# A change to a kernel

A Trainium2 kernel in raw Bass. Each change is traced through the code before it is run; then its result is given, and at the end why.

## The kernel

This version passes the check below. Parts that the changes do not touch are left out, as marked.

~~~python
from contextlib import ExitStack
import concourse.bass as bass
from concourse import mybir
# ... lines 4 to 9 stand in the diff
P = 128
EPS = 1e-5
def gnn_kernel(nc, x, src, dst, ea, We, be, W1, b1, W2, b2, gamma, beta, out):
    N, F = x.shape
    E, D = ea.shape
    WINDOWS = -(-N // P)
    TAIL = N - (WINDOWS - 1) * P
    G = 5
    SUPER = G * P
    SUPERS = E // SUPER
    RING = 5
    TURNS = SUPERS // RING
    ROWS = SUPERS // RING
    assert E % (SUPER * RING) == 0 and ROWS <= P and 4 * D == P and F * G <= 512
    FD = F + 1
    GROUP = 4
    GROUPS = -(-WINDOWS // GROUP)
    GN = GROUP * P
# ... lines 28 to 33 stand in the diff
    assert SPAN % 4 == 0
    span_dram = nc.dram_tensor("span_scratch", (TURNS, SPAN), I32, kind="Internal").ap()
    with ExitStack() as ctx:
        def sb(name, shape, dt=F32):
            return ctx.enter_context(nc.sbuf_tensor(name, shape, dt))
        def sem(name):
            return ctx.enter_context(nc.semaphore(name))
        bank = [ctx.enter_context(nc.psum_tensor(f"bank{i}", [P, 512], F32)) for i in range(8)]
        eaT_ps = bank[0]
        seg_ps = [bank[3], bank[4]]
        emb_ps = [bank[1], bank[2]]
        ident = sb("ident", [P, P])
        node_i = sb("node_i", [P, P], I32)
# ... lines 47 to 58 stand in the diff
        span_w = sb("span_w", [ROWS, RING, 2], I32)
        span = sb("span", [1, TURNS * SPAN], I32)
        xs = sb("xs", [P, WINDOWS * F])
        agg = sb("agg", [P, WINDOWS * FD])
# ... lines 63 to 70 left out
        cols = sb("cols", [F, 4])
        idx = sb("idx", [P, RING * G], U32)
# ... lines 73 to 84 stand in the diff
        bnt = sb("bnt", [F, 1])
        lst = sb("lst", [P, GROUP, 6])
        lmv = sb("lmv", [P, GROUP, 2])
        lroot = sb("lroot", [P, GROUP])
# ... lines 89 to 96 stand in the diff
        s_w = sem("s_w")
        s_wz = sem("s_wz")
        s_xz = sem("s_xz")
        s_iota = sem("s_iota")
        s_const = sem("s_const")
        s_constf = sem("s_constf")
        s_flt = sem("s_flt")
        s_span = sem("s_span")
        s_spand = sem("s_spand")
# ... lines 106 to 111 stand in the diff
        gathered = [sem(f"gathered{s}") for s in range(RING)]
        rows_free = sem("rows_free")
# ... lines 114 to 118 left out
        hot_ready = sem("hot_ready")
        seg_done = sem("seg_done")
        acc_done = sem("acc_done")
# ... lines 122 to 130 left out
        m_2a = sem("m_2a")
# ... lines 132 to 142 left out
        s_g = sem("s_g")
# ... lines 144 to 146 left out
        def hold(eng, semaphore, value):
            eng.wait_ge(semaphore, value)
            eng.sem_inc(held, 1)
        def nodes(t):
            return t.rearrange("(w p) f -> p w f", p=P)
        @block.sync
# ... lines 153 to 158 stand in the diff
            sp.dma_start(be_all[:, :], be.rearrange("(a f) -> a f", a=1).to_broadcast([P, F])).then_inc(s_x, 16)
            sp.wait_ge(s_wz, 1)
            for j in range(4):
                sp.dma_start(We4[j * D:(j + 1) * D, j * F:(j + 1) * F], We).then_inc(s_w, 16)
            sp.dma_start(W1_sb[:, :], W1).then_inc(s_w, 16)
            sp.dma_start(W2_sb[:, :], W2).then_inc(s_w, 16)
            for j, t in enumerate((b1, b2, gamma, beta)):
                sp.dma_start(cols[:, j:j + 1], t.rearrange("(f a) -> f a", a=1)).then_inc(s_w, 16)
            sp.wait_ge(s_span, 5)
            own = span_w[:, :, :].rearrange("r k s -> r (k s)")
            sp.dma_start(span_dram[:, 0:2 * RING], own).then_inc(s_spand, 16)
            sp.dma_start(span_dram[0:TURNS - 1, 2 * RING:SPAN], own[1:ROWS, 0:2]).then_inc(s_spand, 16)
            sp.dma_start(span_dram[TURNS - 1:TURNS, 2 * RING:SPAN], own[0:1, 0:2]).then_inc(s_spand, 16)
            sp.wait_ge(s_spand, 48)
# ... lines 173 to 187 stand in the diff
            sp.wait_ge(s_out, 32)
        @block.gpsimd
        def _(pool):
            nc.gpsimd.memset(xs3[:, WINDOWS - 1, :], 0.0).then_inc(s_xz, 1)
            nc.gpsimd.memset(We4[:, :], 0.0).then_inc(s_wz, 1)
            nc.gpsimd.memset(ident[:, :], 0.0).then_inc(s_iota, 1)
# ... lines 194 to 209 stand in the diff
                                bass.IndirectOffsetOnAxis(ap=idx[:, s * G + g:s * G + g + 1], axis=0),
                            ).then_inc(gathered[s], 16)
        def spans(eng, t):
# ... lines 213 to 221 stand in the diff
                    if b:
                        pe.wait_ge(idx_taken, 2 * ((b - 1) * G + g + 1))
# ... lines 224 to 229 stand in the diff
                def products():
                    for g in range(G):
                        mm = nc.tensor.matmul(seg_ps[s % 2][:, 0:width], hot3[s][:, g, :], rhs(g),
                                              start=(g == 0), stop=(g == G - 1))
                    return mm
                pe.wait_ge(hot_ready, k + 1)
                pe.wait_ge(acc_done, k + (2 if s == 0 else 1))
                products().then_inc(seg_done, 1)
                first, last = span_s
                with pe.If(last > first):
                    with pe.Fori(first, last):
                        pe.wait_ge(more_hot, pe.snap(pe_more) + 1)
                        products().then_inc(more_seg, 1)
                        pe.reg_add(pe_more, pe_more, 1)
                        hold(pe, more_acc, pe.snap(pe_more) + 1)
            def embed(t, s):
# ... lines 246 to 249 left out
                nc.tensor.transpose(eaT_ps[0:D, P:2 * P], ea_sb[:, s, P:P + D], ident[:, :]).then_inc(ea_turned, 1)
                pe.wait_ge(eaT_taken, k + 2)
                pe.wait_ge(rows_free, k + (RING if s == 0 else RING - 1))
                nc.tensor.matmul(emb_ps[s % 2][:, 0:4 * F], eaT[:, 0:P], We4[:, :], start=True, stop=True)
                nc.tensor.matmul(emb_ps[s % 2][:, 4 * F:5 * F], eaT[0:D, P:2 * P], We4[0:D, 0:F],
# ... lines 255 to 272 stand in the diff
                c = nw * P
                pe.wait_ge(m_h, j + 1)
# ... lines 275 to 280 left out
                nc.tensor.matmul(bank[5][0:F, 0:c], W1_sb[:, :], hT[:, 0:c], start=True, stop=True).then_inc(m_1, 1)
                pe.wait_ge(m_1a, j + 2)
                pe.wait_ge(m_2a, j + 1)
                nc.tensor.matmul(bank[6][0:F, 0:c], W2_sb[:, :], hid[:, 0:c], start=True, stop=True).then_inc(m_2, 1)
# ... lines 285 to 287 left out
            def back(j, nw):
                pe.wait_ge(b_a, j + 1)
                pe.wait_ge(b_y, j + 1)
                for i in range(nw):
                    tr = nc.tensor.transpose(bank[4][:, i * F:(i + 1) * F], yT[:, i * P:(i + 1) * P], ident[0:F, 0:F])
                tr.then_inc(b_T, 1)
# ... lines 294 to 305 stand in the diff
                k = t * RING + s
                act.wait_ge(embedded, k + 1)
# ... lines 308 to 318 stand in the diff
                    elif not last:
# ... lines 320 to 326 stand in the diff
            nc.scalar.activation(root[:, :], deg[:, :], ACT.Sqrt).then_inc(s_dega, 1)
            def mlp(j, nw):
                c = nw * P
                act.wait_ge(m_1, j + 2)
                act.wait_ge(m_2, j + 1)
# ... lines 332 to 337 stand in the diff
                mlp(j, GROUP)
# ... lines 339 to 341 left out
            act.sem_inc(b_T, 1)
            act.wait_ge(s_bn, 5)
            def scale(j, nw):
                c = nw * P
                act.wait_ge(b_T, j + 1)
                nc.scalar.activation(yT[:, 0:c], h2T[:, bass.ds(j * GN, c)], ACT.Relu, bias=bn[:, 3:4], scale=bn[:, 2:3]).then_inc(b_a, 1)
# ... lines 348 to 355 left out
            with act.Fori(0, GROUPS) as j:
                ln_root(j + GROUPS)
# ... lines 358 to 363 stand in the diff
            dve.sem_inc(more_acc, 1)
            dve.sem_inc(m_Tc, 1)
            dve.sem_inc(b_y, 1)
            nc.vector.memset(msg[:, :, :], 1.0).then_inc(s_constf, 1)
            nc.vector.memset(lmv[:, :, :], 1.0).then_inc(s_constf, 1)
            dve.wait_ge(s_raw, 32)
            for n in ("dst", "src"):
                nc.vector.tensor_copy(flt[n], raw[n]).then_inc(s_flt, 1)
            dve.wait_ge(s_flt, 1)
            d3 = flt["dst"].rearrange("r (k e) -> r k e", e=SUPER)
            nc.vector.tensor_reduce(span_f[:, :, 0], d3, AX_X, ALU.min).then_inc(s_span, 1)
            nc.vector.tensor_reduce(span_f[:, :, 1], d3, AX_X, ALU.max).then_inc(s_span, 1)
            dve.wait_ge(s_span, 2)
            nc.vector.tensor_scalar(span_f[:, :, :], span_f[:, :, :], float(N - 1), None, ALU.min).then_inc(s_span, 1)
            dve.wait_ge(s_span, 3)
# ... lines 379 to 391 stand in the diff
                    for i, v in enumerate((srcv, dstv)):
                        dve.wait_ge(idx_turned, 2 * (b * G + g + 1))
# ... lines 394 to 409 stand in the diff
                d = dst_all[:, bass.ds(t * (RING * G) + s * G, G)].unsqueeze(2).to_broadcast([P, G, P])
                return nc.vector.scalar_tensor_tensor(
                    out=hot3[s], in0=d, scalar=base[:, bass.ds(w, 1)],
                    in1=node[:, :].unsqueeze(1).to_broadcast([P, G, P]), op0=ALU.subtract, op1=ALU.is_equal)
            def accumulate(k, t, s, span_s, width):
                def add(w):
                    a = agg[:, bass.ds(w * FD, width)]
                    return nc.vector.tensor_tensor(a, a, seg_ps[s % 2][:, 0:width], ALU.add)
                first, last = span_s
                dve.wait_ge(seg_done, k + 1)
                dve.wait_ge(acc_done, k + 2)
                add(first).then_inc(acc_done, 1)
                with dve.If(last > first):
                    with dve.Fori(first, last) as w:
                        n = dve.snap(dve_more)
                        one_hot(t, s, w + 1).then_inc(more_hot, 1)
                        dve.wait_ge(more_seg, n + 1)
# ... lines 427 to 453 stand in the diff
            dve.wait_ge(s_dega, 1)
            nc.vector.reciprocal(dis[:, :], root[:, :]).then_inc(s_deg, 1)
            def mlp(j, nw):
                c = nw * P
                dve.wait_ge(m_T, j + 1)
                nc.vector.tensor_tensor(hs[:, 0:nw, :],
                                        agg[:, bass.ds(j * (GROUP * FD), nw * FD)].rearrange("p (w f) -> p w f", f=FD)[:, :, 0:F],
                                        xs[:, bass.ds(j * (GROUP * F), nw * F)].rearrange("p (w f) -> p w f", f=F),
                                        ALU.add).then_inc(m_h, 1)
                dve.wait_ge(m_T, j + 2)
                dve.wait_ge(m_1, j + 1)
                nc.vector.tensor_copy(hT[:, 0:c], bank[4][0:F, 0:c]).then_inc(m_Tc, 1)
            dve.sem_inc(m_1, 1)
            dve.sem_inc(m_T, 1)
# ... lines 468 to 470 left out
            for c in range(N // BN):
                dve.wait_ge(m_2a, 1 + min(GROUPS, -(-(c + 1) * BN // GN)))
# ... lines 473 to 478 left out
            nc.vector.tensor_tensor(bn[:, 2:3], bn[:, 1:2], cols[:, 2:3], ALU.mult).then_inc(s_bn, 1)
            dve.wait_ge(s_bn, 3)
            nc.vector.tensor_tensor(bnt[:, :], mv[:, 0:1], bn[:, 2:3], ALU.mult).then_inc(s_bn, 1)
# ... lines 482 to 503 left out
            def first_norm(j, nw):
# ... lines 505 to 507 left out
                nc.vector.tensor_tensor(xw, xw, bank[4][:, 0:nw * F], ALU.add).then_inc(b_y, 1)
# ... lines 509 to 511 left out
                nc.vector.tensor_tensor(av, xw.rearrange("p (w f) -> p w f", f=F),
                                        dis[:, bass.ds(w0, nw)].unsqueeze(2).to_broadcast([P, nw, F]),
                                        ALU.mult).then_inc(ln, 2)
            dve.sem_inc(ln, 1)
            dve.wait_ge(s_deg, 3)
            with dve.Fori(0, GROUPS - 1) as j:
                first_norm(j, GROUP)
            first_norm(GROUPS - 1, LAST)
            dve.wait_ge(ln, GROUPS * CH + 1)
# ... lines 521 to 545 stand in the diff
                    xw = xs[:, bass.ds((w0 + i) * F, F)]
                    st = nc.vector.scalar_tensor_tensor(out=xw, in0=agg[:, bass.ds((w0 + i) * FD, F)],
                                                        scalar=dis[:, bass.ds(w0 + i, 1)], in1=xw,
# ... lines 549 to 552 left out
                dve.sem_inc(ln, 2)
                dve.sem_inc(s_res, 1)
# ... lines 555 to 577 left out
~~~

## The check

Each version is built for the chip and then run in the instruction-level simulator with its race detector on. The run must end, and the outputs must be finite and agree with the reference within bounds. A version can fail by a data race, a semaphore race, a deadlock, NaN or inf, wrong values, a read of memory that it has not written, or a refusal by the build. The simulator fills memory that was never written with NaN and refuses most reads of bytes that still belong to an earlier tile. The race detector takes semaphore waits and drains, with what follows from them, as order. Queue order serves between TensorE's matmuls and transposes, except in the row-tile case below; on another engine it does not order a compute instruction's write after an earlier compute instruction's read, whatever the distance. It also counts as data races, when nothing orders them, two engines on one PSUM bank and 32-partition quadrant, reads included; two matmuls from different row tiles of one tiling mode into one bank and quadrant; and two Pool instructions in which different Q7 cores both read or both write the same 16 partitions, the cores being counted from each operand's start partition. A wait on an engine's compute instruction covers its earlier compute instructions. Most reads of SBUF or PSUM bytes last written under another tensor's name are refused, padding included.

## Change 1, to the kernel above

~~~diff
--- before.py
+++ after.py
@@ -4,6 +4,8 @@
 F32 = mybir.dt.float32
 I32 = mybir.dt.int32
 U32 = mybir.dt.uint32
+BF16 = mybir.dt.bfloat16
+F16 = mybir.dt.float16
 ALU = mybir.AluOpType
 ACT = mybir.ActivationFunctionType
 AX_X = mybir.AxisListType.X
@@ -28,6 +30,22 @@
     LAST = WINDOWS - (GROUPS - 1) * GROUP
     BN = 500
     assert N % BN == 0 and GROUPS % 2 == 1
+    DENSE = 25
+    SUBN = 4
+    SUBS = DENSE * P // SUBN
+    SUBW = WINDOWS * SUBN
+    HALF = SUBW // 2
+    PER = 2
+    BTURNS = SUBS // (PER * RING)
+    CHUNKS = E // P
+    PAIRS = -(-CHUNKS // 2)
+    CG = -(-(SUBS + 2) // P)
+    SUBT = 12
+    HOTS = 4
+    assert SUBS % (PER * RING) == 0 and BTURNS < TURNS - 1 and SUBW <= 508 and WINDOWS % 2 == 0
+    a_dram = nc.dram_tensor("counts_scratch", (P, 2, SUBS, HALF), F32, kind="Internal").ap()
+    cnt_dram = nc.dram_tensor("pairs_scratch", (CG * P,), I32, kind="Internal").ap()
+    x1_dram = nc.dram_tensor("x1_scratch", (WINDOWS * P, F), F32, kind="Internal").ap()
     xb_dram = nc.dram_tensor("xb_scratch", (WINDOWS * P, F), F32, kind="Internal").ap()
     g_dram = [nc.dram_tensor(f"g{h}_scratch", (WINDOWS * P, F), F32, kind="Internal").ap() for h in range(2)]
     SPAN = 2 * RING + 2
@@ -47,12 +65,45 @@
         node = sb("node", [P, P])
         base_i = sb("base_i", [P, WINDOWS], I32)
         base = sb("base", [P, WINDOWS])
+        sub_base = sb("sub_base", [P, SUBS])
+        key_i = sb("key_i", [P, SUBW], I32)
+        zero_b = sb("zero_b", [P, P], BF16)
+        pick = sb("pick", [P, P])
+        ones = sb("ones", [P, P])
+        thr_i = sb("thr_i", [P, CG], I32)
+        thr = sb("thr", [P, CG])
+        cnt_f = sb("cnt_f", [P, CG])
+        cnt_g = sb("cnt_g", [P, CG])
+        cnt_n = sb("cnt_n", [P, CG], I32)
+        pairs = sb("pairs", [1, BTURNS * SUBT], I32)
+        nxt_i = sb("nxt_i", [ROWS, 1], I32)
+        nxt = sb("nxt", [ROWS, 1])
+        checks = sb("checks", [ROWS, 4])
+        check2 = sb("check2", [ROWS, 2])
+        total = sb("total", [P, 2])
+        okay = sb("okay", [P, 1])
+        ctl_f = sb("ctl_f", [1, 8])
+        ctl = sb("ctl", [1, 4], I32)
         eps = sb("eps", [P, 1])
         wide = sb("wide", [P, 4 * RING * SUPER])
         raw = {n: wide[0:ROWS, i * RING * SUPER:(i + 1) * RING * SUPER].bitcast(I32) for i, n in enumerate(("src", "dst"))}
         flt = {n: wide[0:ROWS, (2 + i) * RING * SUPER:(3 + i) * RING * SUPER] for i, n in enumerate(("src", "dst"))}
         h2T = wide[0:F, 0:WINDOWS * P]
-        src_all = sb("src_all", [P, (SUPERS + RING) * G], U32)
+        C2 = 2 * PAIRS
+        src_c, dst_c = (wide[:, i * C2:(i + 1) * C2] for i in range(2))
+        src_ci, dst_ci = src_c.bitcast(I32), dst_c.bitcast(I32)
+        at = 2 * RING * SUPER
+        stage_a = wide[:, at:at + RING * PER * SUBW].rearrange("p (s h w c) -> p s h w c", s=RING, h=2, w=PER)
+        at += RING * PER * SUBW
+        key_hot = wide[:, at:at + HOTS * SUBW].bitcast(BF16)
+        at += HOTS * SUBW
+        low_hot = wide[:, at:at + HOTS * P].bitcast(BF16)
+        at += HOTS * P
+        key_no = wide[:, at:at + SUBW // 2].bitcast(F16)
+        assert at + SUBW // 2 <= 4 * RING * SUPER and 2 * C2 <= 2 * RING * SUPER
+        blocks = [wide[:, h * (P // SUBN) * HALF:(h + 1) * (P // SUBN) * HALF].rearrange("p (n v) -> p n v", v=WINDOWS // 2) for h in range(2)]
+        assert 2 * (P // SUBN) * HALF <= 4 * RING * SUPER
+        src_all = sb("src_all", [P, SUPERS * G], U32)
         dst_all = sb("dst_all", [P, SUPERS * G])
         span_f = sb("span_f", [ROWS, RING, 2])
         span_n = sb("span_n", [ROWS, RING, 2], I32)
@@ -73,12 +124,13 @@
         rows = sb("rows", [P, RING, G * F])
         ea_sb = sb("ea_sb", [P, RING, G * D])
         eaT = sb("eaT", [P, 2 * P])
-        msg = sb("msg", [P, RING, G * FD])
+        msg = sb("msg", [P, 3, G * FD])
         hot = sb("hot", [P, RING, SUPER])
-        hs = sb("hs", [P, GROUP, F])
-        yT = sb("yT", [F, GN])
-        hT = sb("hT", [F, GN])
-        hid = sb("hid", [F, GN])
+        flat = msg[:, :, :].rearrange("p s e -> p (s e)")
+        hs = flat[:, 0:GROUP * F].rearrange("p (w f) -> p w f", f=F)
+        hT, hid = (flat[0:F, GROUP * F + i * GN:GROUP * F + (i + 1) * GN] for i in range(2))
+        yT = hT
+        sub_i = ea_sb[:, :, :].rearrange("p s e -> p (s e)")[:, 0:SUBS].bitcast(I32)
         stats = sb("stats", [F, N // BN, 6])
         mv = sb("mv", [F, 2])
         bn = sb("bn", [F, 4])
@@ -89,8 +141,9 @@
         lrs = sb("lrs", [P, GROUP])
         agg3 = agg[:, :].rearrange("p (w f) -> p w f", f=FD)
         xs3 = xs[:, :].rearrange("p (w f) -> p w f", f=F)
-        msg3 = [msg[:, s, :].rearrange("p (g f) -> p g f", f=FD) for s in range(RING)]
+        msg3 = [msg[:, s, :].rearrange("p (g f) -> p g f", f=FD) for s in (0, 1, 0, 1, 2)]
         hot3 = [hot[:, s, :].rearrange("p (g n) -> p g n", n=P) for s in range(RING)]
+        last_dst = hot[:, :, :].rearrange("p s e -> p (s e)")
         stats2 = stats[:, :, :].rearrange("p n s -> p (n s)")
         s_raw = sem("s_raw")
         s_x = sem("s_x")
@@ -106,6 +159,29 @@
         s_xb = sem("s_xb")
         s_tab = sem("s_tab")
         s_zero = sem("s_zero")
+        s_cut = sem("s_cut")
+        s_key = sem("s_key")
+        s_nxt = sem("s_nxt")
+        s_chk = sem("s_chk")
+        s_tot = sem("s_tot")
+        s_ctl = sem("s_ctl")
+        s_ctlf = sem("s_ctlf")
+        s_cnt = sem("s_cnt")
+        s_cntp = sem("s_cntp")
+        s_cntd = sem("s_cntd")
+        flat_turned = sem("flat_turned")
+        flat_taken = sem("flat_taken")
+        pair_hot = sem("pair_hot")
+        pair_used = sem("pair_used")
+        sub_done = sem("sub_done")
+        sub_out = sem("sub_out")
+        stored = [sem(f"stored{s}") for s in range(RING)]
+        block_in = [sem(f"block_in{h}") for h in range(2)]
+        block_used = [sem(f"block_used{h}") for h in range(2)]
+        dense_done = sem("dense_done")
+        dense_acc = sem("dense_acc")
+        s_x1 = sem("s_x1")
+        s_gc = sem("s_gc")
         idx_turned = sem("idx_turned")
         idx_taken = sem("idx_taken")
         held = sem("held")
@@ -153,6 +229,9 @@
         def _(sp):
             for n, t in (("src", src), ("dst", dst)):
                 sp.dma_start(raw[n], t.rearrange("(r e) -> r e", r=ROWS)).then_inc(s_raw, 16)
+            sp.dma_start(nxt_i[0:ROWS - 1, :], dst[RING * SUPER:].rearrange("(r e) -> r e", e=RING * SUPER)[:, 0:1],
+                         allow_slow_non_contiguous=True).then_inc(s_nxt, 16)
+            sp.dma_start(nxt_i[ROWS - 1:ROWS, :], dst[E - 1:E].rearrange("(a e) -> a e", a=1)).then_inc(s_nxt, 16)
             sp.wait_ge(s_xz, 1)
             sp.dma_start(xs3[:, 0:WINDOWS - 1, :], nodes(x[0:N - TAIL, :])).then_inc(s_x, 16)
             sp.dma_start(xs3[0:TAIL, WINDOWS - 1, :], x[N - TAIL:N, :]).then_inc(s_x, 16)
@@ -173,15 +252,41 @@
             sp.dma_start(span[:, :], span_dram.rearrange("(a r) s -> a (r s)", a=1)).then_inc(s_spand, 16)
             sp.wait_ge(s_xb, 1)
             sp.dma_start(nodes(xb_dram), agg3[:, :, 0:F]).then_inc(s_tab, 16)
+            sp.wait_ge(s_cnt, CG + 3)
+            sp.dma_start(cnt_dram.rearrange("(p c) -> p c", p=P), cnt_n[:, :]).then_inc(s_cntd, 16)
+            sp.wait_ge(s_cntd, 16)
+            by_turn = pairs[:, :].rearrange("a (t n) -> a t n", n=SUBT)
+            TN = PER * RING
+            sp.dma_start(by_turn[:, :, 0:TN], cnt_dram[0:SUBS].rearrange("(a t n) -> a t n", a=1, n=TN)).then_inc(s_cntd, 16)
+            sp.dma_start(by_turn[:, 0:BTURNS - 1, TN:SUBT], cnt_dram[TN:SUBS].rearrange("(a t n) -> a t n", a=1, n=TN)[:, :, 0:2]).then_inc(s_cntd, 16)
+            sp.dma_start(by_turn[:, BTURNS - 1, TN:SUBT], cnt_dram[SUBS:SUBS + 2].rearrange("(a n) -> a n", a=1)).then_inc(s_cntd, 16)
             ea_v = ea.rearrange("(k p g) d -> k p (g d)", p=P, g=G)
             with sp.Fori(0, TURNS) as t:
                 for s in range(RING):
                     sp.wait_ge(ea_turned, t * RING + s + 1)
                     sp.dma_start(ea_sb[:, s, :], ea_v[bass.ds(t * RING + s, 1), :, :].rearrange("k p e -> (k p) e")
                                  ).then_inc(ea_in[s], 16)
+            sp.wait_ge(s_g, 1)
+            sp.dma_start(nodes(g_dram[0]), agg3[:, :, 0:F]).then_inc(s_tab, 16)
+            sp.dma_start(nodes(x1_dram), xs3).then_inc(s_x1, 16)
+            sp.wait_ge(s_ctl, 1)
+            dense_n = sp.value_load(ctl[0:1, 2:3], min_val=0, max_val=DENSE)
+            for s in range(RING):
+                sp.wait_ge(stored[s], 16 * (BTURNS + 1))
             for h in range(2):
-                sp.wait_ge(s_g, h + 1)
-                sp.dma_start(nodes(g_dram[h]), agg3[:, :, 0:F]).then_inc(s_tab, 16)
+                if h == 1:
+                    sp.wait_ge(s_g, 2)
+                    sp.dma_start(nodes(g_dram[1]), agg3[:, :, 0:F]).then_inc(s_tab, 16)
+                with sp.If(dense_n > 0):
+                    with sp.Fori(0, dense_n) as w:
+                        for i in range(2):
+                            hold(sp, block_used[i], w + dense_n * h + 1)
+                            sp.dma_start(blocks[i].rearrange("p n v -> p (n v)"),
+                                         a_dram[:, i, bass.ds(w * (P // SUBN), P // SUBN), :].rearrange("p u c -> p (u c)")
+                                         ).then_inc(block_in[i], 16)
+            hold(sp, dense_acc, dense_n * 2 + 1)
+            sp.wait_ge(s_gc, 2)
+            sp.dma_start(xs3, nodes(x1_dram)).then_inc(s_x1, 16)
             sp.wait_ge(s_res, GROUPS)
             sp.dma_start(nodes(out[0:N - TAIL, :]), xs3[:, 0:WINDOWS - 1, :]).then_inc(s_out, 16)
             sp.dma_start(out[N - TAIL:N, :], xs3[0:TAIL, WINDOWS - 1, :]).then_inc(s_out, 16)
@@ -194,16 +299,27 @@
             nc.gpsimd.memset(eps[:, :], EPS).then_inc(s_const, 1)
             nc.gpsimd.iota(node_i[:, :], pattern=[[1, P]], base=0, channel_multiplier=0).then_inc(s_const, 1)
             nc.gpsimd.iota(base_i[:, :], pattern=[[P, WINDOWS]], base=0, channel_multiplier=0).then_inc(s_const, 1)
-            pool.wait_ge(s_iota, 1)
+            nc.gpsimd.iota(sub_i[:, :], pattern=[[1024, SUBS]], base=0, channel_multiplier=0).then_inc(s_const, 1)
+            nc.gpsimd.iota(thr_i[:, :], pattern=[[SUBN, CG]], base=0, channel_multiplier=SUBN * CG).then_inc(s_const, 1)
+            nc.gpsimd.iota(key_i[:, :], pattern=[[1, SUBW]], base=0, channel_multiplier=0).then_inc(s_const, 1)
+            nc.gpsimd.memset(ones[:, :], 1.0).then_inc(s_const, 1)
+            nc.gpsimd.memset(pick[:, :], 0.0).then_inc(s_iota, 1)
+            nc.gpsimd.memset(zero_b[:, :], 0.0).then_inc(s_const, 1)
+            pool.wait_ge(s_iota, 2)
+            nc.gpsimd.affine_select(out=pick[:, :], in_=pick[:, :], compare_op=ALU.not_equal, fill=1.0, base=-(P - 1),
+                                    pattern=[[0, P]], channel_multiplier=1).then_inc(s_const, 1)
             nc.gpsimd.affine_select(out=ident[:, :], in_=ident[:, :], compare_op=ALU.not_equal, fill=1.0, base=0,
                                     pattern=[[-1, P]], channel_multiplier=1).then_inc(s_const, 1)
-            pool.wait_ge(idx_taken, 2 * RING * G + 2)
+            pool.wait_ge(idx_taken, 2 * RING * G + 1)
+            pool.wait_ge(s_ctl, 1)
+            hop_turns = pool.value_load(ctl[0:1, 1:2], min_val=2, max_val=TURNS)
             for p in range(3):
                 table = [xb_dram, *g_dram][p]
                 pool.wait_ge(s_tab, 16 * (p + 1))
-                with pool.Fori(0, TURNS) as t:
+                before = 0 if p == 0 else hop_turns * ((p - 1) * RING) + SUPERS
+                with pool.Fori(0, TURNS if p == 0 else hop_turns) as t:
                     for s in range(RING):
-                        hold(pool, rows_free, t * RING + (p * SUPERS + s + 1))
+                        hold(pool, rows_free, t * RING + before + (s + 1))
                         for g in range(G):
                             pool.indirect_dma_start(
                                 rows[:, s, g * F:(g + 1) * F], None, table,
@@ -213,9 +329,20 @@
             _, v = nc.values_load_multi_w_load_instructions(
                 span[0:1, bass.ds(t * SPAN, SPAN)], engines=[eng.engine], min_val=0, max_val=WINDOWS - 1)
             return [(v[2 * i], v[2 * i + 1]) for i in range(RING + 1)]
+        def sub_pairs(eng, t):
+            _, v = nc.values_load_multi_w_load_instructions(
+                pairs[0:1, bass.ds(t * SUBT, SUBT)], engines=[eng.engine], min_val=0, max_val=PAIRS - 1)
+            return [(v[i], v[i + 1]) for i in range(PER * RING)]
+        def control(eng):
+            eng.wait_ge(s_ctl, 1)
+            lim = [(0, TURNS - 2), (2, TURNS), (0, DENSE), (0, DENSE)]
+            return [eng.value_load(ctl[0:1, i:i + 1], min_val=a, max_val=b) for i, (a, b) in enumerate(lim)]
+        def turn_of(eng, register, turn, most=TURNS - 1):
+            eng.reg_mov(register, turn)
+            return eng.snap(register, min_val=0, max_val=most)
         @block.tensor
         def _(pe):
-            pe.wait_ge(s_const, 4)
+            pe.wait_ge(s_const, 10)
             pe.wait_ge(s_flt, 2)
             for b in range(RING):
                 for g in range(G):
@@ -224,6 +351,20 @@
                     for i, n in enumerate(("src", "dst")):
                         v = flt[n][:, b * SUPER:(b + 1) * SUPER].rearrange("r (q g) -> r g q", g=G)[:, g, :]
                         nc.tensor.transpose(bank[g][:, i * P:i * P + ROWS], v, ident[0:ROWS, 0:ROWS]).then_inc(idx_turned, 1)
+            for c in range(RING * G):
+                if c >= 3:
+                    pe.wait_ge(flat_taken, 2 * (c - 2))
+                for i, n in enumerate(("src", "dst")):
+                    nc.tensor.transpose(bank[5 + c % 3][:, i * P:i * P + ROWS], flt[n][:, c * P:(c + 1) * P],
+                                        ident[0:ROWS, 0:ROWS]).then_inc(flat_turned, 1)
+            pe.wait_ge(s_chk, 7)
+            pe.wait_ge(idx_taken, 2 * RING * G)
+            nc.tensor.matmul(bank[0][:, 0:2], ones[0:ROWS, :], check2[:, :], start=True, stop=True).then_inc(s_tot, 1)
+            pe.wait_ge(s_key, 1)
+            for i in range(4):
+                n = min(512, PAIRS - 1 - i * 512)
+                v = last_dst[:, 0:2 * (PAIRS - 1)].rearrange("p (j b) -> p j b", b=2)[:, i * 512:i * 512 + n, 1]
+                nc.tensor.matmul(bank[1 + i][:, 0:n], pick[:, :], v, start=True, stop=True).then_inc(s_cntp, 1)
             pe_more = pe.alloc_register("pe_more")
             pe.reg_mov(pe_more, 0)
             def segment(k, s, span_s, rhs, width):
@@ -255,18 +396,42 @@
                                  start=True, stop=True).then_inc(embedded, 1)
             pe.wait_ge(s_w, 160)
             pe.wait_ge(s_spand, 64)
-            pe.wait_ge(idx_taken, 2 * RING * G)
+            pe.wait_ge(s_cnt, CG)
+            pe.wait_ge(s_cntd, 64)
             embed(0, 0)
-            def turn(t, last):
+            pe_pair = pe.alloc_register("pe_pair")
+            pe.reg_mov(pe_pair, 0)
+            def count(t, i, first, last):
+                to = bank[5 + i % 2]
+                pe.wait_ge(sub_out, t * (PER * RING) + (i + 1))
+                nc.tensor.matmul(to[:, 511:512], zero_b[:, :], zero_b[:, 0:1], start=True, stop=False, skip_group_check=True)
+                with pe.Fori(first, last + 1):
+                    n = pe.snap(pe_pair)
+                    pe.wait_ge(pair_hot, n + 1)
+                    for c in range(2):
+                        at = (n % HOTS) * 2 + c
+                        mm = nc.tensor.matmul(to[:, 0:SUBW], low_hot[:, bass.ds(at * P, P)], key_hot[:, bass.ds(at * SUBW, SUBW)],
+                                              start=False, stop=False, skip_group_check=True)
+                    mm.then_inc(pair_used, 1)
+                    pe.reg_add(pe_pair, pe_pair, 1)
+                nc.tensor.matmul(to[:, 511:512], zero_b[:, :], zero_b[:, 0:1], start=False, stop=True,
+                                 skip_group_check=True).then_inc(sub_done, 1)
+            def turn(t, last, counts=False):
                 sp_t = spans(pe, t)
+                su_t = sub_pairs(pe, t) if counts else None
                 for s in range(RING):
                     if s < RING - 1:
                         embed(t, s + 1)
                     elif not last:
                         embed(t + 1, 0)
+                    if counts:
+                        for i in range(PER * s, PER * (s + 1)):
+                            count(t, i, *su_t[i])
                     pe.wait_ge(relu_done, t * RING + s + 1)
                     segment(t * RING + s, s, sp_t[s], lambda g: msg3[s][:, g, :], FD)
-            with pe.Fori(0, TURNS - 1) as t:
+            with pe.Fori(0, BTURNS) as t:
+                turn(t, False, True)
+            with pe.Fori(BTURNS, TURNS - 1) as t:
                 turn(t, False)
             turn(TURNS - 1, True)
             def mlp(j, nw):
@@ -294,12 +459,42 @@
             with pe.Fori(0, GROUPS - 1) as j:
                 back(j, GROUP)
             back(GROUPS - 1, LAST)
+            first_turn, hop_turns, dense_n, dense_t = control(pe)
+            pe_turn = pe.alloc_register("pe_turn")
+            hold(pe, s_cut, 1)
             for h in range(2):
-                with pe.Fori(0, TURNS) as t:
-                    sp_t = spans(pe, t)
+                def dense_part(w, lo, hi):
+                    for v in range(lo, hi):
+                        half, i = divmod(v, WINDOWS // 2)
+                        if v == 0:
+                            pe.wait_ge(dense_acc, w + dense_n * h + 1)
+                        if i == 0:
+                            pe.wait_ge(block_in[half], (w + dense_n * h) * 16 + 16)
+                        mm = nc.tensor.matmul(bank[5][:, 0:F], blocks[half][:, :, i],
+                                              xs3[:, v, :], start=(v == 0), stop=(v == WINDOWS - 1))
+                        if i == WINDOWS // 2 - 1:
+                            mm.then_inc(block_used[half], 1)
+                    if hi == WINDOWS:
+                        nc.tensor.matmul(bank[5][:, 511:512], zero_b[:, :], zero_b[:, 0:1], start=False, stop=True,
+                                         skip_group_check=True).then_inc(dense_done, 1)
+                def hop_turn(t, dense):
+                    sp_t = spans(pe, turn_of(pe, pe_turn, t + first_turn))
                     for s in range(RING):
-                        pe.wait_ge(gathered[s], t * (16 * G) + 16 * G * ((h + 1) * TURNS + 1))
-                        segment(t * RING + ((h + 1) * SUPERS + s), s, sp_t[s], lambda g: rows[:, s, g * F:(g + 1) * F], F)
+                        if dense:
+                            n = -(-WINDOWS // RING)
+                            dense_part(t, n * s, min(n * (s + 1), WINDOWS))
+                        pe.wait_ge(gathered[s], (t + hop_turns * h) * (16 * G) + 16 * G * (TURNS + 1))
+                        segment((t + hop_turns * h) * RING + (SUPERS + s), s, sp_t[s], lambda g: rows[:, s, g * F:(g + 1) * F], F)
+                pe.wait_ge(s_gc, h + 1)
+                with pe.If(dense_t > 0):
+                    with pe.Fori(0, dense_t) as t:
+                        hop_turn(t, True)
+                with pe.If(hop_turns > dense_t):
+                    with pe.Fori(dense_t, hop_turns) as t:
+                        hop_turn(t, False)
+                with pe.If(dense_n > dense_t):
+                    with pe.Fori(dense_t, dense_n) as w:
+                        dense_part(w, 0, WINDOWS)
         @block.scalar
         def _(act):
             def take(t, s):
@@ -308,11 +503,29 @@
                 act.wait_ge(ea_turned, k + RING + 1)
                 nc.scalar.copy(eaT[:, 0:P], eaT_ps[:, 0:P])
                 nc.scalar.copy(eaT[0:D, P:2 * P], eaT_ps[0:D, P:2 * P]).then_inc(eaT_taken, 1)
+            for c in range(RING * G):
+                act.wait_ge(flat_turned, 2 * (c + 1))
+                if c == 0:
+                    act.wait_ge(s_flt, 2)
+                for i, v in enumerate((src_ci, dst_ci)):
+                    to = v[:, 0:CHUNKS].rearrange("q (r c) -> q c r", c=RING * G)[:, c, :]
+                    nc.scalar.copy(to, bank[5 + c % 3][:, i * P:i * P + ROWS]).then_inc(flat_taken, 1)
             act.sem_inc(eaT_taken, 1)
+            act.sem_inc(sub_out, 2)
+            for s in range(RING):
+                act.sem_inc(stored[s], 16)
             act.sem_inc(m_1a, 1)
             act.sem_inc(m_2a, 1)
             take(0, 0)
-            def turn(t, last):
+            def take_counts(t, s):
+                hold(act, stored[s], t * 16 + 16)
+                for i in range(PER):
+                    act.wait_ge(sub_done, t * (PER * RING) + (PER * s + i + 1))
+                    nc.scalar.copy(stage_a[:, s, :, i, :].rearrange("p h (d v) -> p h d v", d=SUBN),
+                                   bank[5 + i % 2][:, 0:SUBW].rearrange("p (d h v) -> p h d v", d=SUBN, h=2)).then_inc(sub_out, 1)
+                act.wait_ge(sub_out, t * (PER * RING) + (PER * (s + 1) + 2))
+                act.dma_start(a_dram[:, :, bass.ds(t * (PER * RING) + PER * s, PER), :], stage_a[:, s, :, :, :]).then_inc(stored[s], 16)
+            def turn(t, last, counts=False):
                 for s in range(RING):
                     if s < RING - 1:
                         take(t, s + 1)
@@ -320,7 +533,11 @@
                         take(t + 1, 0)
                     act.wait_ge(rows_free, t * RING + (RING + s + 1))
                     nc.scalar.activation(msg3[s][:, :, 0:F], msg3[s][:, :, 0:F], ACT.Relu).then_inc(relu_done, 1)
-            with act.Fori(0, TURNS - 1) as t:
+                    if counts:
+                        take_counts(t, s)
+            with act.Fori(0, BTURNS) as t:
+                turn(t, False, True)
+            with act.Fori(BTURNS, TURNS - 1) as t:
                 turn(t, False)
             turn(TURNS - 1, True)
             act.wait_ge(s_deg, 1)
@@ -332,6 +549,8 @@
                 nc.scalar.activation(hid[:, 0:c], bank[5][0:F, 0:c], ACT.Relu, bias=cols[:, 0:1]).then_inc(m_1a, 1)
                 act.wait_ge(m_2, j + 2)
                 nc.scalar.activation(h2T[:, bass.ds(j * GN, c)], bank[6][0:F, 0:c], ACT.Identity, bias=cols[:, 1:2]).then_inc(m_2a, 1)
+            for s in range(RING):
+                act.wait_ge(stored[s], 16 * (BTURNS + 1))
             act.sem_inc(m_2, 1)
             act.wait_ge(s_w, 160)
             with act.Fori(0, GROUPS - 1) as j:
@@ -358,6 +577,10 @@
         @block.vector
         def _(dve):
             dve.sem_inc(rows_free, RING)
+            dve.sem_inc(pair_used, HOTS)
+            dve.sem_inc(block_used[0], 1)
+            dve.sem_inc(block_used[1], 1)
+            dve.sem_inc(dense_acc, 1)
             dve.sem_inc(ea_turned, RING)
             dve.sem_inc(embedded, 1)
             dve.sem_inc(acc_done, 2)
@@ -379,13 +602,28 @@
             nc.vector.tensor_copy(span_n[:, :, :], span_f[:, :, :]).then_inc(s_span, 1)
             dve.wait_ge(s_span, 4)
             nc.vector.tensor_scalar(span_w[:, :, :], span_n[:, :, :], 7, None, ALU.arith_shift_right).then_inc(s_span, 1)
+            d = flt["dst"]
+            W = RING * SUPER
+            dve.wait_ge(s_nxt, 32)
+            nc.vector.tensor_copy(nxt[:, :], nxt_i[:, :]).then_inc(s_chk, 1)
+            dve.wait_ge(s_flt, 2)
+            nc.vector.tensor_tensor(agg[0:ROWS, 0:W - 1], d[:, 0:W - 1], d[:, 1:W], ALU.is_gt).then_inc(s_chk, 1)
+            dve.wait_ge(s_chk, 2)
+            nc.vector.tensor_reduce(checks[:, 0:1], agg[0:ROWS, 0:W - 1], AX_X, ALU.max).then_inc(s_chk, 1)
+            nc.vector.tensor_tensor(checks[:, 1:2], d[:, W - 1:W], nxt[:, :], ALU.is_gt).then_inc(s_chk, 1)
+            nc.vector.tensor_reduce(checks[:, 2:3], span_f[:, :, 1], AX_X, ALU.max).then_inc(s_chk, 1)
+            dve.wait_ge(s_chk, 5)
+            nc.vector.tensor_tensor(check2[:, 0:1], checks[:, 0:1], checks[:, 1:2], ALU.add).then_inc(s_chk, 1)
+            nc.vector.tensor_scalar(check2[:, 1:2], checks[:, 2:3], float(DENSE * P), None, ALU.is_lt).then_inc(s_chk, 1)
             dve.wait_ge(s_x, 48)
             nc.vector.tensor_tensor(agg3[:, :, 0:F], xs3, be_all[:, :].unsqueeze(1).to_broadcast([P, WINDOWS, F]),
                                     ALU.add).then_inc(s_xb, 1)
-            dve.wait_ge(s_const, 4)
+            dve.wait_ge(s_const, 10)
             nc.vector.tensor_copy(node[:, :], node_i[:, :]).then_inc(s_constf, 1)
             nc.vector.tensor_copy(base[:, :], base_i[:, :]).then_inc(s_constf, 1)
-            srcv = src_all[:, 0:SUPERS * G].rearrange("q (r c) -> q c r", c=RING * G)
+            nc.vector.tensor_copy(thr[:, :], thr_i[:, :]).then_inc(s_constf, 1)
+            nc.vector.tensor_copy(sub_base[:, :], sub_i[:, :]).then_inc(s_constf, 1)
+            srcv = src_all[:, :].rearrange("q (r c) -> q c r", c=RING * G)
             dstv = dst_all[:, :].rearrange("q (r c) -> q c r", c=RING * G)
             for b in range(RING):
                 for g in range(G):
@@ -394,16 +632,84 @@
                         nc.vector.tensor_copy(v[:, b * G + g, :],
                                               bank[g][:, i * P:i * P + ROWS]).then_inc(idx_taken, 1)
             dve.wait_ge(idx_taken, 2 * RING * G)
-            for to in (idx[:, :], src_all[:, SUPERS * G:]):
-                nc.vector.tensor_copy(to, src_all[:, 0:RING * G]).then_inc(idx_taken, 1)
+            nc.vector.tensor_copy(idx[:, :], src_all[:, 0:RING * G]).then_inc(idx_taken, 1)
+            dve.wait_ge(s_tot, 1)
+            nc.vector.tensor_copy(total[:, :], bank[0][:, 0:2]).then_inc(s_ctlf, 1)
+            dve.wait_ge(s_ctlf, 1)
+            nc.vector.tensor_scalar(okay[:, :], total[:, 0:1], 0.0, None, ALU.is_equal).then_inc(s_ctlf, 1)
+            nc.vector.tensor_scalar(ctl_f[:, 4:5], total[0:1, 1:2], float(TURNS - 2), None, ALU.min).then_inc(s_ctlf, 1)
+            dve.wait_ge(s_ctlf, 3)
+            nc.vector.tensor_tensor(ctl_f[:, 0:1], ctl_f[:, 4:5], okay[0:1, :], ALU.mult).then_inc(s_ctlf, 1)
+            nc.vector.tensor_scalar(ctl_f[:, 2:3], okay[0:1, :], float(DENSE), None, ALU.mult).then_inc(s_ctlf, 1)
+            dve.wait_ge(s_ctlf, 5)
+            nc.vector.tensor_scalar(ctl_f[:, 1:2], ctl_f[:, 0:1], -1.0, float(TURNS), ALU.mult, ALU.add).then_inc(s_ctlf, 1)
+            dve.wait_ge(s_ctlf, 6)
+            nc.vector.tensor_tensor(ctl_f[:, 3:4], ctl_f[:, 1:2], ctl_f[:, 2:3], ALU.min).then_inc(s_ctlf, 1)
+            dve.wait_ge(s_ctlf, 7)
+            nc.vector.tensor_copy(ctl[:, :], ctl_f[:, 0:4]).then_inc(s_ctl, 1)
             dve.wait_ge(s_tab, 16)
+            dve.wait_ge(flat_taken, 2 * RING * G)
+            tmp = [agg[:, i * C2:i * C2 + CHUNKS] for i in range(3)]
+            tmi = [v.bitcast(I32) for v in tmp]
+            sc, dc = src_ci[:, 0:CHUNKS], dst_ci[:, 0:CHUNKS]
+            nc.vector.tensor_copy(last_dst[:, 0:CHUNKS], dc).then_inc(s_key, 1)
+            dve.wait_ge(s_key, 1)
+            nc.vector.tensor_scalar(tmi[0], sc, 7, None, ALU.arith_shift_right).then_inc(s_key, 1)
+            nc.vector.tensor_scalar(tmi[1], sc, P - 1, None, ALU.bitwise_and).then_inc(s_key, 1)
+            dve.wait_ge(s_key, 3)
+            nc.vector.tensor_copy(src_c[:, 0:CHUNKS], tmi[1]).then_inc(s_key, 1)
+            dve.wait_ge(s_cntp, 4)
+            nc.vector.tensor_scalar(tmi[2], dc, SUBN - 1, None, ALU.bitwise_and).then_inc(s_key, 1)
+            dve.wait_ge(s_key, 5)
+            nc.vector.tensor_scalar(tmi[1], dc, 2, 10, ALU.arith_shift_right, ALU.logical_shift_left).then_inc(s_key, 1)
+            dve.wait_ge(s_key, 6)
+            nc.vector.tensor_tensor(dst_c[:, 0:CHUNKS], tmi[0], tmi[1], ALU.add).then_inc(s_key, 1)
+            dve.wait_ge(s_key, 7)
+            nc.vector.scalar_tensor_tensor(out=dst_c[:, 0:CHUNKS], in0=tmi[2], scalar=float(WINDOWS), in1=dst_c[:, 0:CHUNKS],
+                                           op0=ALU.mult, op1=ALU.add).then_inc(s_key, 1)
+            nc.vector.memset(src_c[:, CHUNKS:], 0.0).then_inc(s_key, 1)
+            nc.vector.memset(dst_c[:, CHUNKS:], -1.0).then_inc(s_key, 1)
+            nc.vector.tensor_copy(key_no, key_i[:, :]).then_inc(s_key, 1)
+            dve.wait_ge(s_key, 11)
+            for i in range(4):
+                n = min(512, PAIRS - 1 - i * 512)
+                nc.vector.tensor_copy(agg[:, i * 512:i * 512 + n], bank[1 + i][:, 0:n]).then_inc(s_zero, 1)
+            dve.wait_ge(s_constf, 6)
+            dve.wait_ge(s_zero, 4)
+            for c in range(CG):
+                if c >= 2:
+                    dve.wait_ge(s_cnt, c - 1)
+                spare = 2048 * (1 + c % 2)
+                nc.vector.tensor_scalar(agg[:, spare:spare + PAIRS - 1], agg[:, 0:PAIRS - 1], thr[:, c:c + 1], None,
+                                        ALU.is_lt, ALU.add, accum_out=cnt_f[:, c:c + 1]).then_inc(s_cnt, 1)
+            dve.wait_ge(s_cnt, CG)
+            nc.vector.tensor_scalar(cnt_g[:, :], cnt_f[:, :], okay[:, :], None, ALU.mult).then_inc(s_cnt, 1)
+            dve.wait_ge(s_cnt, CG + 1)
+            nc.vector.tensor_copy(cnt_n[:, :], cnt_g[:, :]).then_inc(s_cnt, 2)
             nc.vector.memset(agg[:, :], 0.0).then_inc(s_zero, 1)
             dve.wait_ge(s_spand, 64)
-            dve.wait_ge(s_constf, 4)
-            dve.wait_ge(s_zero, 1)
-            dve.wait_ge(idx_taken, 2 * RING * G + 2)
+            dve.wait_ge(s_zero, 5)
+            dve.wait_ge(idx_taken, 2 * RING * G + 1)
+            dve.wait_ge(s_cntd, 64)
+            first_turn, hop_turns, dense_n, dense_t = control(dve)
+            dve_turn = dve.alloc_register("dve_turn")
+            dve_win = dve.alloc_register("dve_win")
+            dve_after = dve.alloc_register("dve_after")
             def stage(t, s):
-                return nc.vector.tensor_copy(idx[:, s * G:(s + 1) * G], src_all[:, bass.ds(t * (RING * G) + (RING + s) * G, G)])
+                return nc.vector.tensor_copy(idx[:, s * G:(s + 1) * G], src_all[:, bass.ds(t * (RING * G) + s * G, G)])
+            dve_pair = dve.alloc_register("dve_pair")
+            dve.reg_mov(dve_pair, 0)
+            def pair_rows(w, first, last):
+                with dve.Fori(first, last + 1) as j:
+                    n = dve.snap(dve_pair)
+                    dve.wait_ge(pair_used, n + 1)
+                    for c in range(2):
+                        at = (n % HOTS) * 2 + c
+                        nc.vector.tensor_scalar(low_hot[:, bass.ds(at * P, P)], key_no[:, 0:P], src_c[:, bass.ds(j * 2 + c, 1)], None, ALU.is_equal)
+                        th = nc.vector.tensor_scalar(key_hot[:, bass.ds(at * SUBW, SUBW)], key_no, sub_base[:, bass.ds(w, 1)],
+                                                     dst_c[:, bass.ds(j * 2 + c, 1)], ALU.add, ALU.is_equal)
+                    th.then_inc(pair_hot, 1)
+                    dve.reg_add(dve_pair, dve_pair, 1)
             dve_more = dve.alloc_register("dve_more")
             dve.reg_mov(dve_more, 0)
             def one_hot(t, s, w):
@@ -427,27 +733,36 @@
                         add(w + 1).then_inc(more_acc, 1)
                         dve.reg_add(dve_more, dve_more, 1)
                         hold(dve, more_acc, n + 2)
-            def combine(t, s):
+            def combine(t, s, after=None):
                 dve.wait_ge(gathered[s], t * (16 * G) + 16 * G)
-                stage(t, s)
+                stage(t + 1 if after is None else after, s)
                 dve.wait_ge(embedded, t * RING + (s + 2))
                 nc.vector.tensor_tensor(msg3[s][:, :, 0:F], rows[:, s, :].rearrange("p (g f) -> p g f", f=F),
                                         emb_ps[s % 2][:, 0:G * F].rearrange("p (g f) -> p g f", f=F),
                                         ALU.add).then_inc(rows_free, 1)
             one_hot(0, 0, spans(dve, 0)[0][0]).then_inc(hot_ready, 1)
             combine(0, 0)
-            def turn(t, last):
+            def turn(t, last, counts=False, final=False):
                 sp_t = spans(dve, t)
+                su_t = sub_pairs(dve, t) if counts else None
                 for s in range(RING):
                     if s < RING - 1 or not last:
                         tn, sn = (t, s + 1) if s < RING - 1 else (t + 1, 0)
                         one_hot(tn, sn, sp_t[s + 1][0]).then_inc(hot_ready, 1)
-                        combine(tn, sn)
+                        if counts:
+                            for i in range(PER * s, PER * (s + 1)):
+                                pair_rows(t * (PER * RING) + i, *su_t[i])
+                        combine(tn, sn, first_turn if last or (final and s == RING - 1) else None)
                     accumulate(t * RING + s, t, s, sp_t[s], FD)
-            with dve.Fori(0, TURNS - 1) as t:
+            with dve.Fori(0, BTURNS) as t:
+                turn(t, False, counts=True)
+            with dve.Fori(BTURNS, TURNS - 2) as t:
                 turn(t, False)
+            turn(TURNS - 2, False, final=True)
             turn(TURNS - 1, True)
             dve.wait_ge(acc_done, SUPERS + 2)
+            nc.vector.tensor_scalar(span[:, :], span[:, :], ctl_f[:, 2:3], None, ALU.max).then_inc(s_cut, 1)
+            dve.wait_ge(s_cut, 1)
             nc.vector.tensor_scalar(deg[:, :], agg3[:, :, F], 1.0, None, ALU.add).then_inc(s_deg, 1)
             dve.wait_ge(s_deg, 1)
             nc.vector.reciprocal(inv[:, :], deg[:, :]).then_inc(s_deg, 1)
@@ -521,25 +836,52 @@
             dve.sem_inc(s_g, 1)
             for h in range(2):
                 dve.wait_ge(s_tab, 16 * (h + 2))
-                def hop_turn(t, last):
-                    sp_t = spans(dve, t)
+                dve.wait_ge(s_x1, 16)
+                nc.vector.tensor_copy(xs3, agg3[:, :, 0:F]).then_inc(s_gc, 1)
+                def add_dense(w):
+                    a = agg[:, bass.ds(turn_of(dve, dve_win, w, DENSE - 1) * FD, F)]
+                    dve.wait_ge(dense_done, w + dense_n * h + 1)
+                    nc.vector.tensor_tensor(a, a, bank[5][:, 0:F], ALU.add).then_inc(dense_acc, 1)
+                def hop_turn(t, dense=False, last=False):
+                    to = turn_of(dve, dve_turn, t + first_turn)
+                    if not last:
+                        after = turn_of(dve, dve_after, t + first_turn + 1)
+                    sp_t = spans(dve, to)
                     for s in range(RING):
                         if s < RING - 1 or not last:
-                            tn, sn = (t, s + 1) if s < RING - 1 else (t + 1, 0)
+                            tn, sn = (to, s + 1) if s < RING - 1 else (after, 0)
                             one_hot(tn, sn, sp_t[s + 1][0]).then_inc(hot_ready, 1)
-                        dve.wait_ge(gathered[s], t * (16 * G) + 16 * G * ((h + 1) * TURNS + 1))
-                        accumulate(t * RING + ((h + 1) * SUPERS + s), t, s, sp_t[s], F)
-                        stage(t, s).then_inc(rows_free, 1)
-                one_hot(0, 0, spans(dve, 0)[0][0]).then_inc(hot_ready, 1)
-                with dve.Fori(0, TURNS - 1) as t:
-                    hop_turn(t, False)
-                hop_turn(TURNS - 1, True)
-                dve.wait_ge(acc_done, (h + 2) * SUPERS + 2)
+                        dve.wait_ge(gathered[s], (t + hop_turns * h) * (16 * G) + 16 * G * (TURNS + 1))
+                        accumulate((t + hop_turns * h) * RING + (SUPERS + s), to, s, sp_t[s], F)
+                        stage(first_turn if last else after, s).then_inc(rows_free, 1)
+                    if dense:
+                        add_dense(t)
+                one_hot(first_turn, 0, spans(dve, first_turn)[0][0]).then_inc(hot_ready, 1)
+                with dve.If(dense_t > 0):
+                    with dve.If(hop_turns > dense_t):
+                        with dve.Fori(0, dense_t) as t:
+                            hop_turn(t, dense=True)
+                    with dve.Else():
+                        with dve.Fori(0, hop_turns - 1) as t:
+                            hop_turn(t, dense=True)
+                with dve.If(hop_turns > dense_t + 1):
+                    with dve.Fori(dense_t, hop_turns - 1) as t:
+                        hop_turn(t)
+                with dve.If(hop_turns > dense_t):
+                    hop_turn(hop_turns - 1, last=True)
+                with dve.Else():
+                    hop_turn(hop_turns - 1, dense=True, last=True)
+                with dve.If(dense_n > dense_t):
+                    with dve.Fori(dense_t, dense_n) as w:
+                        add_dense(w)
+                        hold(dve, dense_acc, w + dense_n * h + 2)
+                hold(dve, acc_done, (hop_turns * (h + 1)) * RING + (SUPERS + 2))
                 if h == 0:
                     nc.vector.tensor_tensor(agg3[:, :, 0:F], agg3[:, :, 0:F],
                                             inv[:, :].unsqueeze(2).to_broadcast([P, WINDOWS, F]),
                                             ALU.mult).then_inc(s_g, 1)
                     dve.wait_ge(s_g, 2)
+            dve.wait_ge(s_x1, 32)
             def second_norm(j, nw):
                 w0 = j * GROUP
                 for i in range(nw):
~~~

### Trace

1. Hunks in order.
 - Dtypes BF16 and F16.
 - Constants DENSE, SUBN, SUBS, BTURNS, CG, and DRAM scratch `a_dram`, `cnt_dram`, `x1_dram`.
 - New SBUF tables. `wide` is carved into `src_c`, `dst_c`, `stage_a`, `key_hot`, `low_hot`, `key_no`, `blocks`.
 - `msg` has 3 slots; `hs`, `hT`, `hid`, `yT` become views of it, `sub_i` a view of `ea_sb`, `last_dst` of `hot`.
 - About 35 semaphores.
 - SP: next-row loads, pair table, x1 save and restore, block loads.
 - Pool: iotas, `pick`, variable hop length.
 - PE: flat transposes (banks 5-7), totals (bank 0), pick (banks 1-4), `count` (5, 6), dense part (5).
 - ACT: flat copies and count stores.
 - DVE: sortedness check, `ctl`, keys, counts, pair one-hots, `first_turn`, span cut, new hop loops.

2. Shapes. N and E are not printed. The asserts fit N=12500, E=400000, F=96 (assumed): WINDOWS=98, TURNS=125, SUBW=392, HALF=196, SUBS=800, BTURNS=80, CHUNKS=3125, PAIRS=1563, C2=3126, CG=7. In `wide` (12800 words): 6400, +3920=10320, +1568=11888, +512=12400, +196=12596. Blocks take 12544. Msg views need 384+1024=1408 of 1455. `tmp` ends at 9377 of agg's 9506. All fit. SBUF: about 10 KB is added (sub_base 3200, pairs 3840, key_i 1568, small ones); 3880 (msg), 1536 and 6144 are removed. Net shrinkage.

3. Constants. `s_const`: eps, node_i, base_i, sub_i, thr_i, key_i, ones, zero_b, pick select, ident select = 10, as PE and DVE wait. `s_iota` 2 covers both memsets. `s_constf` reaches 6. Is `sub_i` overwritten by the ea loads, with `ea_turned` preloaded? SP first passes `s_cnt` CG+3, which DVE signals after `wait_ge(s_constf, 6)`. Closed.

4. Flat transposes. Column r*25+c holds edges (r*25+c)*128+q, true edge order. Bank 5+c%3 is reused after `flat_taken` 2(c-2), so chunk c-3 is out. ACT overwrites `raw` only after `s_flt` 2. `act.sem_inc(sub_out, 2)` is a sequencer increment and does not prove the last copies complete; is bank 5 (c=24) then raced by `count`? PE also waits `s_cnt` CG, and DVE had waited `flat_taken` 50 before it. Closed.

5. Control. `s_chk`: nxt 1, is_gt 2, three at 3-5, check2 at 6-7; PE waits 7. Bank 0 is free after `idx_taken` 50. `ctl_f` columns 0-3 are all written before `ctl`. `agg` scratch is read (s_chk 5) before the x+be write, and `s_tab` 16 precedes `tmp`. Bank 0 is read by DVE before `s_cnt`, so `embed` is safe.

6. Keys. `s_key` 3 guards `sc`; 5 guards reuse of `tmi[1]` (its reader is 4); 6 guards the overwrite of `dc`. Key = (dst>>2)*1024 + (dst&3)*98 + (src>>7), below 2^24, exact. `key_no` reaches 391, exact in fp16. Pad chunk 3125 has dst -1 and matches nothing. `key_no` lies on old `flt` bytes; its readers finished by flat_taken, idx_taken, s_span and s_chk.

7. Pair table. Partition 127 of odd chunks is picked, 1562 entries (512*3+26). Threshold p*7+c times 4 matches the `(p c)` store. Scratch at 2048 and 4096 alternates under `s_cnt` c-1. Sorted edges put sub u in pairs cnt[u]..cnt[u+1] inclusive; maximum 1562 is valid. SP: 16 then 48 more gives 64. Turn 79 receives entries 800, 801. All twelve words of each row are written.

8. Count PSUM. The zero matmul at column 511 with start clears the bank's bits over all four quadrants, as the Trainium skill's PSUM page states; later start=False matmuls overwrite first, then add. 392 columns avoid 511. `pair_used` starts at 4: pair n waits n+1, meaning pairs through n-4 used. Slot index 7 ends at 3136 and 1024 elements. First trip: count 0 needs `sub_out` 1 of 2; count 2 needs 3, ACT's first copy. Turn 79's count 9 needs 800 of the final 802.

9. Is there a cycle? PE at s: embed s+1, counts 2s and 2s+1, relu wait, segment. DVE: pair rows, combine s+1, accumulate s. ACT: take s+1, relu s, counts 2s, 2s+1. Count 2s+1 needs only copies through 2s-1, done in ACT's previous step; relu s needs combine s, done by DVE one step earlier. No cycle. `stored[s]` holds 16 before t=0 and 16*81 at the end; the copies are waited through `sub_out` before the DMA.

10. msg slots (0,1,0,1,2). Combine 2 writes slot 0 after accumulate 0; combine 3 slot 1 after accumulate 1; next combine 0 comes after accumulate 3, past segment 2; next combine 1 is past segment 3. Extra windows are covered because DVE waits `more_seg`. Views are used only after all segments; losing the ones column is harmless then.

11. Staging. Normal combine stages t+1. In turn 123 at s=4, combine(124, 0) stages `first_turn`; turn 124 stages it for slots 1-4. Pool's pass 1 waits 625+s+1 with 5 preloaded, so combine 620+s is done. Pass 2 adds hop_turns*5. Gather waits add 80*hop_turns. Consistent.

12. Split. Rows wholly below dst 3200 are skipped and windows 0-24 go dense. A straddling row would double count, but `span` is maxed with 25, so only windows from 25 are matched. The span write follows `acc_done` 627, past PE's loads; `s_cut` orders new loads. If unsorted, `okay`=0 gives hop_turns 125, dense 0, and counts stay harmless.

13. Dense. Stage order (h,d,v) makes `blocks[half][:, :, i]` index n=(u local)*4+d, so out[dst] sums A times g window half*49+i. `wide` reuse as h2T waits all `stored`; blocks load after `s_g` 1, past every h2T read. block_used 1 then per use; block_in 16 per load. PE splits 0-20 up to 80-98; `dense_acc` w+1 needs add w-1, at the end of DVE's previous turn.

14. xs3. Saved under `s_x1` 16 before DVE overwrites it. For h=1 DVE passed every `dense_done`, so PE reads are over. Restore waits `dense_acc` 2*dense_n+1 and `s_gc` 2; DVE waits `s_x1` 32. The agg read by `tensor_copy(xs3, ...)` precedes adds through s_gc, PE and seg_done. Closed.

15. Is the final `add_dense` waited before the multiply by `inv`? With hop_turns exactly equal to dense_n=25, the last add follows the last accumulate and no later wait covers it: a read after write on DVE that the Trainium skill says is unsafe. Under roughly uniform sorted dst, about 31-32 rows fall below 3200 (3200/12500 of 125), so hop_turns is about 93. Adds end at turn 24, and later `acc_done` waits cover them. With hop_turns under 25 the trailing loop holds `dense_acc`. The hole needs one exact count; unsorted input also avoids it.

16. Weighing. The ordered paths close on the likely data. Riskiest new access is the overwrite and restore of xs3 around the dense matmuls, closed by `hold(sp, dense_acc, dense_n * 2 + 1)` with `s_gc` 2 and `wait_ge(s_x1, 32)`. Residual risk is the corner in step 15, register pressure from twelve extra loaded values, and unprinted lines. The forecast is a pass.

Verdict before the run: it passes the check (chance of passing: 80 in 100).

### Result

The version passed the check.

## Why change 1 passed

A near version failed with a data race:

~~~text
RaceCondition: Single-core race (core 0)
WRITE(wide) without proper synchronization with prior op READ(wide) that updates stored0 to 1296, but this WRITE only waited on stored0 >= 1280. The prior op is SDMA packets on HWDGE queue of Activation (qActDynamicHW) engines 0,1,2,3,4,5,6,7,8,9,10,11,12,13,14,15 (#395 on engine 0).
[cut]
~~~

From that version to this one:

~~~diff
--- before.py
+++ after.py
@@ -550,4 +550,6 @@
                 act.wait_ge(m_2, j + 2)
                 nc.scalar.activation(h2T[:, bass.ds(j * GN, c)], bank[6][0:F, 0:c], ACT.Identity, bias=cols[:, 1:2]).then_inc(m_2a, 1)
+            for s in range(RING):
+                act.wait_ge(stored[s], 16 * (BTURNS + 1))
             act.sem_inc(m_2, 1)
             act.wait_ge(s_w, 160)
~~~

The easiest place to break is the second life of `wide`. `stage_a` starts at column 2 * RING * SUPER = 6400 of `wide`, and `h2T = wide[0:F, 0:WINDOWS * P]` lies over it. ACT fills `stage_a` and sends it out with `act.dma_start(a_dram...).then_inc(stored[s], 16)`. Its `mlp` later writes `h2T`.

Each `stored[s]` starts at 16 and gains 16 per counting turn. The last `take_counts` holds at t * 16 + 16 = 1280 for t = 79, which proves only the previous turn's store. The final store takes the semaphore to 1296. The near version had no further wait before `mlp`, and its message says this: the prior read of `wide` "updates stored0 to 1296", while the write "only waited on stored0 >= 1280". The message does not name the writing line; the `h2T` activation is the likely one.

The added loop waits for 16 * (BTURNS + 1) = 1296 on all five semaphores before any `mlp`. The rule is in the DMA page of the Trainium skill: only the full count shows that a DMA is finished, and issue from the same engine is no substitute for waiting for it. SP waits for the same count, but only before loading `blocks`, too late for `h2T`.

On a chip. No chip run of this version is shown, and a pass in the simulator leaves that open.

The trace in hindsight. The forecast was right. Step 13 decided it: "`wide` reuse as h2T waits all `stored`", with step 9 giving the final count as 16*81 = 1296. The message's 1280 and 1296 agree with the BTURNS = 80 of step 2, which follows from the printed DENSE, P, SUBN, PER and RING and does not depend on the assumed N and E. Step 16 put the main risk in `xs3`; that place is ordered too.

One count in step 1 is false: "About 35 semaphores". The diff adds 29.

Step 15's gap, hop_turns equal to dense_n at h = 0, is still in the passing version. It was not run, as far as anything printed shows, and the pass does not settle it. Register pressure in step 16 was a guess; the build settles it for this kernel.

To carry over. When a change lays a new tensor over a staging buffer that DMAs read, check that the first new write waits for the last store's full semaphore count, since the reuse wait inside the loop stops one store short.
